# A change to a kernel

A Trainium2 kernel in raw Bass. Each change is traced through the code before it is run; then its result is given, and at the end why.

## The inputs

From the reference program:

~~~python
kernel_name = 'mk_flamingo_gated_d2_seqx_r8_a7bb2d'
~~~

The reference program's inputs, by name, type and shape:

~~~text
x: float32 [64, 64, 256]
ctx_2048: float32 [64, 64, 256]
g_xattn: float32 [2]
g_ffn: float32 [2]
L0_xattn_q_w: float32 [256, 2048]
L0_xattn_q_b: float32 [2048]
L0_xattn_k_w: float32 [256, 2048]
L0_xattn_k_b: float32 [2048]
L0_xattn_v_w: float32 [256, 2048]
L0_xattn_v_b: float32 [2048]
L0_xattn_ki_w: float32 [256, 2048]
L0_xattn_ki_b: float32 [2048]
L0_xattn_vi_w: float32 [256, 2048]
L0_xattn_vi_b: float32 [2048]
L0_xattn_o_w: float32 [2048, 256]
L0_xattn_o_b: float32 [256]
L0_xattn_nq_s: float32 [2048]
L0_xattn_nkt_s: float32 [2048]
L0_xattn_nki_s: float32 [2048]
L0_ffn_W: float32 [256, 256]
L0_ffn_b: float32 [256]
L0_ffn_lora_A: float32 [8, 16, 256]
L0_ffn_lora_B: float32 [8, 256, 16]
L0_ffn_gate_w: float32 [8, 256]
L0_ffn_gate_b: float32 [8]
L1_ffn_A: float32 [8, 64, 256]
L1_ffn_Bw: float32 [8, 256, 64]
L1_ffn_Wg: float32 [8, 256]
~~~

## The kernel

This version passes the check below. Parts that the changes do not touch are left out, as marked.

~~~python
from contextlib import ExitStack
import concourse.bass as bass
from concourse import mybir
F32 = mybir.dt.float32
F32R = mybir.dt.float32r
I32 = mybir.dt.int32
ALU = mybir.AluOpType
ACT = mybir.ActivationFunctionType
AXX = mybir.AxisListType.X
P = 128
BATCH, SEQ, D = 64, 64, 256
H, HD = 16, 128
INNER = H * HD
PAIRS = H // 2
DC = D // P
# ... lines 16 to 32 left out
        self.sem, self.per = sem, per
    def count(self, g, i):
        return g * self.per + (i + 1)
    def wait(self, eng, g, i):
        if not isinstance(g, int) or self.count(g, i) > 0:
            eng.wait_ge(self.sem, self.count(g, i))
class Chain:
    def __init__(self, eng, sem):
        self.eng, self.sem, self.base, self.n = eng, sem, 0, 0
    def start(self, base):
        self.base, self.n = base, 0
    def mark(self, ins):
        self.n += 1
        ins.then_inc(self.sem, 1)
    def wait(self):
        self.eng.wait_ge(self.sem, self.base + self.n)
    def link(self, ins):
        self.mark(ins)
        self.wait()
def rsqrt_guess(dve, chain, y, t, v):
    chain.link(dve.tensor_scalar(t.bitcast(I32), v.bitcast(I32), 1, None, ALU.logical_shift_right))
    chain.link(dve.tensor_scalar(y.bitcast(I32), t.bitcast(I32), -1.0, float(RSQRT_SEED), ALU.mult, ALU.add))
def rsqrt_newton(dve, chain, y, t, v, steps):
    for _ in range(steps):
        chain.link(dve.tensor_tensor(t, y, y, ALU.mult))
        chain.link(dve.scalar_tensor_tensor(out=t, in0=t, scalar=-0.5, in1=v, op0=ALU.mult, op1=ALU.mult))
        chain.link(dve.scalar_tensor_tensor(out=y, in0=t, scalar=1.5, in1=y, op0=ALU.add, op1=ALU.mult))
def moments(dve, chain, moment, var_eps, stats):
    for t in range(NT):
        chain.mark(dve.bn_aggr(moment[:, t, :], stats[:, t, :]))
    chain.wait()
    chain.link(dve.tensor_scalar(var_eps, moment[:, :, 1], LN_EPS, None, ALU.add))
def is_body(b, n):
    return isinstance(b, int) and b == n
def identity(pool, sem, ident):
    pool.memset(ident, 0.0).then_inc(sem, 1)
    pool.wait_ge(sem, 1)
    pool.affine_select(out=ident, in_=ident, compare_op=ALU.not_equal, fill=1.0, base=0,
                       pattern=[[-1, P]], channel_multiplier=1).then_inc(sem, 1)
IDENT_READY = 2
BSQ_READY = 2
PREP_USES = 2 + 2 * 10
# ... lines 75 to 81 stand in the diff
    return last
def layers(nc, stack, x, ctx, g_xattn, g_ffn, q_w, q_b, ki_w, ki_b, vi_w, vi_b, o_w, o_b, nq_s, nki_s,
           lora_w, b0, lora_a, lora_b, gate_w, gate_b, exp_a, exp_b, wg1, out, v_dram, o_dram, c_dram):
    x_t = x.rearrange("b s d -> (b s) d").rearrange("(g t p) d -> g p t d", g=NG, p=P)
    c_t = ctx.rearrange("b s d -> (b s) d").rearrange("(g t p) d -> g p t d", g=NG, p=P)
    c_pairs = ctx.rearrange("(g q t b) s d -> t q g b s d", g=NG, q=2, t=2)
    out_t = out.rearrange("b s d -> (b s) d").rearrange("(g t p) d -> g p t d", g=NG, p=P)
    def sb(name, shape, dt=F32):
        return stack.enter_context(nc.sbuf_tensor(name, shape, dt))
    def both(name, shape):
        return sb(name + "_hi", shape, F32R), sb(name + "_lo", shape, F32R)
    def sem(name):
        return stack.enter_context(nc.semaphore(name))
    def signal(name, per):
        return Signal(sem(name), per)
    ident = sb("ident", [P, P])
    ones = sb("ones", [P, P])
    tg = sb("tg", [P, 4])
    tgh = sb("tgh", [P, 1])
    obias = sb("obias", [P, D])
    bias0 = sb("bias0", [P, D])
    gbias = sb("gbias", [P, E0])
    prefer = sb("prefer", [P, NT, E0])
    vecs = sb("vecs", [P, 5 * H])
    qscale = sb("qscale", [P, H])
    qbias = sb("qbias", [P, H])
    bsq = sb("bsq", [P, 2, H])
    beta = sb("beta", [P, 2])
    gram = sb("gram", [P, 2, DC, D + 1])
    w_hi = {n: sb(f"{n}_hi", [P, DC, INNER], F32R) for n in "qk"}
    w_lo = {n: sb(f"{n}_lo", [P, DC, INNER], F32R) for n in "qk"}
    sv = sb("sv", [P, 2, 2, DC, 2 * HD], F32R)
    so = sb("so", [P, 2, 2, 2, D], F32R)
    xin = sb("xin", [P, NT, D])
    cin = sb("cin", [P, NT, D])
    xs = sb("xs", [P, DC, GT])
    cs = sb("cs", [P, DC, GT])
    xres = sb("xres", [P, NT, D])
    stats = sb("stats", [P, NT, 6])
# ... lines 121 to 132 left out
    with ExitStack() as early:
        raw = [early.enter_context(nc.sbuf_tensor(f"raw{i}", [P, INNER], F32)) for i in range(4)]
# ... lines 135 to 143 left out
    pt = sb("pt", [P, 2, 2, P])
# ... lines 145 to 148 left out
    with ExitStack() as early:
        wt = early.enter_context(nc.sbuf_tensor("wt", [P, H, D + 1], F32))
# ... lines 151 to 156 left out
    with ExitStack() as early:
        vraw = early.enter_context(nc.sbuf_tensor("vraw", [P, DC, INNER], F32))
# ... lines 159 to 173 left out
    ct = sb("ctf", [P, DC, GT])
    with ExitStack() as early:
        xa = early.enter_context(nc.sbuf_tensor("xa", [P, NT, C0 + E0], F32))
        xg = early.enter_context(nc.sbuf_tensor("xg", [P, NT, C0], F32))
        xgt = (early.enter_context(nc.sbuf_tensor("xgt_hi", [P, GT], F32R)),
               early.enter_context(nc.sbuf_tensor("xgt_lo", [P, GT], F32R)))
    with ExitStack() as early:
        hmt = (early.enter_context(nc.sbuf_tensor("hmt_hi", [P, 2, CT1, P], F32R)),
               early.enter_context(nc.sbuf_tensor("hmt_lo", [P, 2, CT1, P], F32R)))
    th = sb("th", [P, B_NT, DC, D])
    stats2 = sb("stats2", [P, NT, 6])
    moment2 = sb("moment2", [P, NT, 2])
    var_eps2 = sb("var_eps2", [P, NT])
    ntmp2 = sb("ntmp2", [P, NT])
    rstd2 = sb("rstd2", [P, NT])
    shift2 = sb("shift2", [P, NT])
    lg0 = sb("lg0", [P, NT, E0])
    work = sb("work", [P, NT, E0])
    pick = [sb(f"pick{i}", [P, NT, E0]) for i in range(2)]
    top = sb("top", [P, 2, NT])
    best = sb("best", [P, NT])
    gexp = sb("gexp", [P, NT])
    gw = sb("gw", [P, 2, NT])
    gates = sb("gates", [P, NT, E0])
    csum = sb("csum", [P, NT])
    lg1 = sb("lg1", [P, NT, E1])
    ex1 = sb("ex1", [P, NT, E1])
    coef = sb("coef", [P, NT, E1])
    gt = sb("gt", [E1, GT])
    banks = [stack.enter_context(nc.psum_tensor(f"bank{i}", [P, 512], F32)) for i in range(8)]
    o_ps, pj_ps, at_ps, pv_ps, side = banks[0:2], banks[2:4], banks[4], banks[5], banks[6:8]
    s_ident = sem("s_ident")
    s_ones = sem("s_ones")
    s_vec = sem("s_vec")
    s_gate = sem("s_gate")
    s_bias = sem("s_bias")
    s_obias = sem("s_obias")
    s_tanh = sem("s_tanh")
# ... lines 212 to 218 stand in the diff
    s_chain = sem("s_chain")
    s_vraw = sem("s_vraw")
    s_oraw = sem("s_oraw")
    s_vhi = sem("s_vhi")
    s_vlo = sem("s_vlo")
    s_ohi = sem("s_ohi")
    s_olo = sem("s_olo")
    s_vkept = [sem(f"s_vkept{i}") for i in range(2)]
    s_okept = [sem(f"s_okept{i}") for i in range(2)]
    s_late = sem("s_late")
    late_full = signal("late_full", 7)
    late_hi = signal("late_hi", 7)
    late_lo = signal("late_lo", 7)
    sv_in = [signal(f"sv_in{i}", 16 * PAIRS // 2) for i in range(2)]
    so_in = [signal(f"so_in{i}", 16 * PAIRS // 2) for i in range(2)]
    xin_in = signal("xin_in", 16)
    cin_in = signal("cin_in", 64)
    xres_in = signal("xres_in", 16)
    xres_ready = signal("xres_ready", 1)
    scales_ready = signal("scales_ready", 1)
    xn_ready = signal("xn_ready", 1)
    tr_full = signal("tr_full", NT)
    tr_read = signal("tr_read", NT)
    gr_full = signal("gr_full", NT)
    gr_read = signal("gr_read", 2 * NT)
    diag_ready = signal("diag_ready", 1)
    rk_full = signal("rk_full", 1)
    rr_ready = signal("rr_ready", 1)
    split_hi = signal("split_hi", 2)
    split_lo = signal("split_lo", 2)
    pj_full = signal("pj_full", 3 * H)
    pj_read = signal("pj_read", 3 * H)
    qk_full = signal("qk_full", H)
    l_ready = signal("l_ready", H)
    e_ready = signal("e_ready", H)
    p_ready = signal("p_ready", H)
    pt_full = signal("pt_full", H)
    pt_ready = [signal(f"pt_ready{i}", H) for i in range(2)]
# ... lines 257 to 327 left out
    for (name, i, _, read), bank in FIRST:
        HOME[name, i, 0] = banks[bank], newest[bank]
        newest[bank] = read, 0, i
    for b in range(NG):
        for name, i, part, read in SIDE:
            if part in parts_of(b):
                bank = 6 + count % 2
                HOME[name, i, b + GROUP[part]] = banks[bank], newest[bank]
# ... lines 336 to 348 left out
    for g, uses, where in END:
        for (name, i, _, read), bank in zip(uses, where):
            HOME[name, i, g] = banks[bank], newest[bank]
# ... lines 352 to 358 left out
    def turned_rows(g, t):
        if g >= NEXT:
            return [v["q"][:, 0, t * C1:(t + 1) * C1].rearrange("p (k n) -> p k n", k=CT1) for v in (w_hi, w_lo)]
# ... lines 362 to 407 left out
    def attention_parts(g, h):
        return [v["k"][:, 0, 0:GT] for v in (w_hi, w_lo)] if (g, h) == (LAST, H - 2) else [ao_hi, ao_lo]
# ... lines 410 to 415 left out
    def _(sp):
# ... lines 417 to 460 left out
            return c_dram[g] if isinstance(g, int) else c_dram[bass.ds(g, 1)].rearrange("g p n -> p (g n)")
        def keep_context(g):
            dst = turned_view(g)
            sp.wait_ge(tr_read.sem, tr_read.count(g, NT - 1))
            sp.dma_start(dst, cs[:, :, :].rearrange("p c n -> p (c n)")).then_inc(cs_kept.sem, 16)
        def load_context(g):
            if is_body(g, 0):
                sp.wait_ge(s_olo, PAIRS)
            else:
                sp.wait_ge(att_full.sem, att_full.count(g - 1, 1))
                sp.wait_ge(csum_ready.sem, csum_ready.count(g - 1, 0))
            sp.dma_start(cin2[:, :, :], view(c_t, g)).then_inc(cin2_in.sem, 16)
            src = turned_view(g)
            sp.wait_ge(cs_kept.sem, cs_kept.count(g, 15))
            sp.dma_start(ct[:, :, :].rearrange("p c n -> p (c n)"), src).then_inc(ctf_in.sem, 16)
        def load_residual(g):
            x2_ready.wait(sp, g - 1, 1)
            sp.dma_start(xres[:, :, :], view(x_t, g)).then_inc(xres_in.sem, 16)
        def store(g):
            sp.wait_ge(y_ready.sem, y_ready.count(g, 1))
            sp.dma_start(view(out_t, g), x2[:, :, :]).then_inc(out_sent.sem, 16)
        def store_half(g, j):
            sp.wait_ge(y_ready.sem, y_ready.count(g, j))
            sp.dma_start(out_t[g][:, 2 * j:2 * j + 2, :], tokens(g)[:, 2 * j:2 * j + 2, :]).then_inc(out_sent.sem, 16)
        def body(b):
            for h in range(1, H, 2):
                fetch_outputs(b, (h - 1) // 2)
                if h + 3 < H:
                    fetch_values(b, (h + 3) // 2, h)
                elif not is_body(b, NG - 1):
                    fetch_values(b, (h + 3 - H) // 2, h)
                if h == 7 and not is_body(b, 1):
                    store(b - 2)
                if h == 9 and not is_body(b, NG - 1):
                    keep_context(b + 1)
                if h == 11:
                    load_residual(b)
                if h == 13 and b + 2 < NG:
# ... lines 499 to 510 stand in the diff
        sp.dma_start(vraw[:, :, :], vi_w.rearrange("(c p) n -> p c n", p=P)).then_inc(s_vraw, 16)
        sp.dma_start(tg[:, 0:2], g_xattn.partition_broadcast(P)).then_inc(s_gate, 16)
        sp.dma_start(tg[:, 2:4], g_ffn.partition_broadcast(P)).then_inc(s_gate, 16)
        sp.dma_start(obias[:, :], o_b.partition_broadcast(P)).then_inc(s_bias, 16)
        sp.dma_start(bias0[:, :], b0.partition_broadcast(P)).then_inc(s_bias, 16)
        sp.dma_start(gbias[:, :], gate_b.partition_broadcast(P)).then_inc(s_bias, 16)
        load_residual(0)
        sp.dma_start(oraw[:, :, :], o_w.rearrange("(h p) d -> p h d", h=H)).then_inc(s_oraw, 16)
        keep_context(0)
        load_inputs(1)
        keep_values(0)
        keep_values(1)
        for h in range(H):
            if h % 2:
                keep_outputs((h - 1) // 2)
                if h == 9:
                    keep_context(1)
                if h == 13:
                    load_inputs(2)
            elif h:
                if h // 2 + 1 < PAIRS:
                    keep_values(h // 2 + 1)
                if h == H - 4:
                    load_late()
            if h >= H - 3 and h % 2:
                fetch_values(0, (h + 3 - H) // 2, h)
        load_context(0)
        body(1)
        for b in range(2, NG - 1):
            body(b)
        body(NG - 1)
        store(NEXT)
        store_half(LAST, 0)
        store_half(LAST, 1)
        out_sent.wait(sp, LAST, 31)
    @block.gpsimd
    def _(pool):
        identity(pool, s_ident, ident[:, :])
        pool.memset(ones[:, :], 1.0).then_inc(s_ones, 1)
# ... lines 550 to 560 stand in the diff
            for t in range(NT):
                last = pool.tensor_tensor(xres[:, t, :], xres[:, t, :], obias[:, :], ALU.add)
            last.then_inc(xres_ready.sem, 1)
        def with_mixture_bias(s):
            pool.wait_ge(xn1_ready.sem, xn1_ready.count(s, 0))
            if s == LAST:
                pool.wait_ge(xn_half[0], 1)
            for t in range(NT):
                last = pool.tensor_tensor(xres[:, t, :], xres[:, t, :], bias0[:, :], ALU.add)
            last.then_inc(x1b_ready.sem, 1)
        def with_context_sum(s):
            pool.wait_ge(xn2_ready.sem, xn2_ready.count(s, 0))
            if s == LAST:
                pool.wait_ge(xn_half[1], 1)
            pool.wait_ge(csum_ready.sem, csum_ready.count(s, 0))
            for t in range(NT):
                x = tokens(s)[:, t, :]
                last = pool.tensor_tensor(x, x, csum[:, t:t + 1].to_broadcast([P, D]), ALU.add)
            last.then_inc(x2c_ready.sem, 1)
        def body(b):
            with_mixture_bias(b - 1)
            with_context_sum(b - 1)
            if not is_body(b, NG):
                with_output_bias(b)
        with_output_bias(0)
        body(1)
        for b in range(2, NG - 1):
            body(b)
        body(NG - 1)
        body(NG)
    @block.scalar
    def _(act):
# ... lines 593 to 599 stand in the diff
            if p == 0:
                act.wait_ge(s_vraw, 16)
            if p >= 2:
                act.wait_ge(pj_full.sem, pj_full.count(0, 3 * (2 * p - 3) + 1))
                act.wait_ge(s_vkept[p % 2], 16 * (p // 2))
            act.activation(v_half(sv, p, 0), vraw[:, :, 2 * p * HD:2 * (p + 1) * HD], ACT.Copy).then_inc(s_vhi, 1)
        def output_high(p):
            if p == 0:
                act.wait_ge(s_oraw, 16)
            if p >= 2:
                act.wait_ge(o_full.sem, o_full.count(0, 2 * p - 3))
                act.wait_ge(s_okept[p % 2], 16 * (p // 2))
            act.activation(v_half(so, p, 0), oraw[:, 2 * p:2 * p + 2, :], ACT.Copy).then_inc(s_ohi, 1)
        def normalise(g):
            act.wait_ge(scales_ready.sem, scales_ready.count(g, 0))
            for t in range(NT):
                last = act.activation(xin[:, t, :], xin[:, t, :], ACT.Identity, scale=rstd[:, t:t + 1],
                                      bias=shift[:, t:t + 1])
            last.then_inc(xn_ready.sem, 1)
        def transposed(g, t):
            act.wait_ge(tr_full.sem, tr_full.count(g, t))
            if t == 0:
                cs_kept.wait(act, g - 1, 15)
            b = bank_of("tr", t, g)
            act.activation(xs[:, :, t * P:(t + 1) * P], b[:, 0:D].rearrange("p (c n) -> p c n", c=DC), ACT.Copy)
            act.activation(cs[:, :, t * P:(t + 1) * P],
                           b[:, D:2 * D].rearrange("p (c n) -> p c n", c=DC), ACT.Copy).then_inc(tr_read.sem, 1)
        def split_context(g):
            act.wait_ge(tr_read.sem, tr_read.count(g, NT - 1))
            pj_full.wait(act, g - 1, 3 * (H - 1) + 1)
            act.activation(ct_hi[:, :, :], cs[:, :, :], ACT.Copy).then_inc(split_hi.sem, 1)
        def split_tokens(g):
            pj_full.wait(act, g - 1, 3 * (H - 1) + 2)
            act.activation(xt_hi[:, :, :], xs[:, :, :], ACT.Copy).then_inc(split_hi.sem, 1)
        def attn_hi(g, h):
            act.wait_ge(pv_full.sem, pv_full.count(g, h))
            act.activation(attention_parts(g, h)[0][:, :], attention_bank(g, h)[:, :], ACT.Identity,
                           bias=vecs[:, 4 * H + h % H:4 * H + h % H + 1]).then_inc(ao_hi_ready.sem, 1)
        def exps(g, h):
# ... lines 639 to 646 left out
        def project(g, h, j):
# ... lines 648 to 652 left out
            elif j == 1:
# ... lines 654 to 748 left out
        def step(b, h):
            main = live(b, h)
            share(b, h, "a")
            if live(b, h - ATT_LAG):
                attn_hi(b, h - ATT_LAG)
# ... lines 754 to 759 left out
            if live(b, h - 1):
                exps(b, h - 1)
            if main:
                project(b, h, 1)
                if h == H - 1 and not is_body(b, NG - 1):
                    split_context(b + 1)
            share(b, h, "d")
            if main:
                project(b, h, 2)
                if h == H - 1 and not is_body(b, NG - 1):
                    split_tokens(b + 1)
            share(b, h, "e")
        def end():
            later_normalise(LAST, 0, xres, xn1_ready, (2, 3))
            for j in range(2):
                turned(LAST, "xt1", j, xt1_full, x2t[0], xt1_hi_ready)
            for t in range(NT):
                mixture_rows(LAST, t)
            for t in range(NT):
                expert_high(NEXT, t)
            gate_exp(LAST)
            gated_high(LAST)
            later_normalise(LAST, 1, tokens(LAST), xn2_ready, (2, 3))
            for j in range(B_NT):
                affinity(LAST, j)
            later_normalise(LAST, 2, tokens(LAST), xn3_ready, (2, 3))
            for j in range(2):
                turned(LAST, "xt3", j, xt3_full, x2t[0], xt3_hi_ready)
            turned_gates(LAST)
            expert_exp(LAST)
            for t in range(NT):
                expert_high(LAST, t)
        high_part(0)
        high_part(1)
        high_part(2)
        normalise(0)
        transposed(0, 0)
        transposed(0, 1)
# ... lines 798 to 811 stand in the diff
            step(0, h)
        for h in range(H):
            step(1, h)
        for b in range(2, NG - 1):
            for h in range(H):
                step(b, h)
        for h in range(H):
            step(LAST, h)
        exps(LAST, H - 1)
        attn_hi(LAST, H - 3)
        prob_copy(LAST, H - 2)
        expert_exp(NEXT)
        attn_hi(LAST, H - 2)
        prob_copy(LAST, H - 1)
        attn_hi(LAST, H - 1)
# ... lines 827 to 850 stand in the diff
                                     wt[:, h, c * P:D + 1], start=h == 0, stop=h == H - 1)
                if f == 3:
                    last.then_inc(s_prep, 1)
        def take(name, j, g):
            bank, before = HOME[name, j, g]
            if before is not None:
                read, group, i = before
                read.wait(pe, group, i)
            return bank
        def transposes(b, t):
            g, dst = b + 1, take("tr", t, b + 1)
            if t == 0:
                pe.wait_ge(xn_ready.sem, xn_ready.count(g, 0))
                pe.wait_ge(cin_in.sem, cin_in.count(g, 63))
                split_lo.wait(pe, g - 1, 1)
            for n, src in enumerate((xin, cin)):
                for c in range(DC):
                    last = pe.transpose(dst[:, (2 * n + c) * P:(2 * n + c + 1) * P], src[:, t, c * P:(c + 1) * P],
                                        ident[:, :])
            last.then_inc(tr_full.sem, 1)
        def gram_products(b, t):
            g = b + 1
            pe.wait_ge(tr_read.sem, tr_read.count(g, t))
            for n, src in enumerate((xs, cs)):
                dst = take("gr", 2 * t + n, g)
                for c in range(DC):
                    last = pe.matmul(dst[:, c * P:D + 1], src[:, c, t * P:(t + 1) * P],
                                     gram[:, n, c, c * P:D + 1], start=c == 0, stop=c == DC - 1)
            last.then_inc(gr_full.sem, 1)
        def norms(b):
            dst = take("rk", 0, b + 1)
            pe.wait_ge(diag_ready.sem, diag_ready.count(b + 1, 0))
            pe.matmul(dst[:, :], ones[:, :], diag[:, :, :].rearrange("p t n -> p (t n)"),
                      start=True, stop=True).then_inc(rk_full.sem, 1)
        def prob_transpose(g, h):
            pe.wait_ge(p_ready.sem, p_ready.count(g, h))
            if (g, h) == (LAST, H - 2):
                pj_read.wait(pe, g, 3 * H - 2)
# ... lines 889 to 891 left out
            for q in range(2):
                last = pe.transpose(bank[:, q * P:(q + 1) * P],
                                    prob[:, 2 * q:2 * q + 2, :].rearrange("p t l -> p (t l)"), ident[:, :])
# ... lines 895 to 946 left out
        def project(g, h, j):
# ... lines 948 to 952 left out
            for c in range(DC):
                last = three(pe, b[:, :], (w_hi[n][:, c, cols], w_lo[n][:, c, cols]), (hi[:, c, :], lo[:, c, :]),
                             start=c == 0, stop=c == DC - 1)
            last.then_inc(pj_full.sem, 1)
        def turned(s, name, j, src, full):
            dst = take(name, j, s)
            for t in range(2):
                for c in range(DC):
                    last = pe.transpose(dst[:, (t * DC + c) * P:(t * DC + c + 1) * P],
                                        src[:, 2 * j + t, c * P:(c + 1) * P], ident[:, :])
# ... lines 963 to 970 left out
        def gated_rows(s):
            dst = take("xg", 0, s)
            pe.wait_ge(xg_ready.sem, xg_ready.count(s, 0))
            for t in range(NT):
                last = pe.transpose(dst[:, t * P:(t + 1) * P], xg[:, t, :], ident[:, :])
# ... lines 976 to 989 left out
        def affinity(s, t):
# ... lines 991 to 993 left out
            elif s == LAST or t == 0:
# ... lines 995 to 1021 left out
        def gate_logits(s):
            dst = take("lg", 0, s)
            pe.wait_ge(gt_ready.sem, gt_ready.count(s, 0))
            for t in range(NT):
                last = pe.transpose(dst[:, t * E1:(t + 1) * E1], gt[:, t * P:(t + 1) * P], ident[0:E1, 0:E1])
# ... lines 1027 to 1033 left out
        def expert_turned(s, t):
            dst, rows = take("hm", t, s), chosen(s, t)
            pe.wait_ge(hm_ready.sem, hm_ready.count(s, t))
            for k in range(CT1):
                last = pe.transpose(dst[:, k * P:(k + 1) * P], rows[:, k * P:(k + 1) * P], ident[:, :])
# ... lines 1039 to 1048 left out
        def late_turned(u):
# ... lines 1050 to 1052 left out
            for src, rows, at in late_uses[u][0]:
                last = pe.transpose(dst[:, at:at + rows], src, ident[0:rows, 0:rows])
# ... lines 1055 to 1115 left out
        def step(b, h):
# ... lines 1117 to 1119 left out
            if live(b, h - ATT_LAG):
                attend(b, h - ATT_LAG)
# ... lines 1122 to 1162 left out
            for t in range(NT):
                last = mixture_lora(LAST, dst[t // 2], t)
                if t % 2:
                    last.then_inc(lora_full.sem, 1)
            awake(take("aff", 0, LAST), 4)
            pe.wait_ge(x2_ready.sem, x2_ready.count(LAST, 1))
            awake(take("aff", 0, LAST), 14)
            pe.wait_ge(scales[1].sem, scales[1].count(LAST, 0))
            awake(take("aff", 0, LAST), 3)
            for t in range(NT):
                affinity(LAST, t)
            for j in range(2):
                second_attention(LAST, j)
            for j in range(2):
                expert_out(NEXT, j)
            pe.wait_ge(scales[2].sem, scales[2].count(LAST, 0))
            awake(take("xt3", 0, LAST), 3)
            pe.wait_ge(xn_half[2], 1)
            turned(LAST, "xt3", 0, xn, xt3_full)
            pe.wait_ge(xn3_ready.sem, xn3_ready.count(LAST, 0))
            turned(LAST, "xt3", 1, xn, xt3_full)
            awake(take("gt", 0, LAST), 4)
            turned_gates(LAST)
            expert_rows(LAST, 0)
            gate_logits(LAST)
            expert_rows(LAST, 1)
            expert_rows(LAST, 2)
            expert_turned(LAST, 0)
            expert_rows(LAST, 3)
            expert_turned(LAST, 1)
            expert_out(LAST, 0, (0,))
            expert_turned(LAST, 2)
            expert_out(LAST, 0, (1,))
            expert_turned(LAST, 3)
            expert_out(LAST, 1)
        pe.wait_ge(s_ident, IDENT_READY)
        pe.wait_ge(s_vec, 80)
        pe.transpose(banks[TURN_BANKS][:, 0:5 * H], vrow[:, :], ident[0:5 * H, 0:5 * H]).then_inc(s_prep, 1)
        pe.wait_ge(s_ones, 1)
# ... lines 1202 to 1229 stand in the diff
        for t in range(NT):
            gram_products(-1, t)
        for h in range(H):
            if h == ATT_LAG:
                pe.wait_ge(s_ptzero, 1)
            step(0, h)
        for h in range(H):
            step(1, h)
        for b in range(2, NG - 1):
            for h in range(H):
                step(b, h)
        for h in range(H):
            step(LAST, h)
        scores(LAST, H - 1)
        gate_logits(NEXT)
        output(LAST, H - 4)
        attend(LAST, H - 3)
        prob_transpose(LAST, H - 2)
        attend(LAST, H - 2)
        prob_transpose(LAST, H - 1)
        output(LAST, H - 3)
        attend(LAST, H - 1)
        output(LAST, H - 2)
        output(LAST, H - 1)
        end()
    @block.vector
    def _(dve):
        chain = Chain(dve, s_chain)
        use = [0]
        def prepared(bank):
            use[0] += 1
            dve.wait_ge(s_prep, use[0])
            return banks[bank]
# ... lines 1263 to 1278 stand in the diff
                              v_half(sv, p, 0).bitcast(F32), ALU.subtract).then_inc(s_vlo, 1)
        def output_low(p):
            dve.wait_ge(s_ohi, p + 1)
            dve.tensor_tensor(v_half(so, p, 1), oraw[:, 2 * p:2 * p + 2, :], v_half(so, p, 0).bitcast(F32),
                              ALU.subtract).then_inc(s_olo, 1)
        def gram_copies(n):
            b = prepared(TURN_BANKS)
            dve.tensor_copy(gram[:, n, 0, 0:P], b[:, 0:P])
            dve.tensor_scalar(gram[:, n, 0, P:D + 1], b[:, P:D + 1], 2.0, None, ALU.mult).then_inc(s_prepev, 1)
            b = prepared(TURN_BANKS + 1)
            dve.tensor_copy(gram[:, n, 1, P:D], b[:, P:D])
            dve.tensor_scalar(gram[:, n, 1, D:D + 1], b[:, D:D + 1], 2.0, None, ALU.mult).then_inc(s_prepev, 1)
        def tile_stats(g):
            dve.wait_ge(xin_in.sem, xin_in.count(g, 15))
            for t in range(NT):
                chain.mark(dve.bn_stats(stats[:, t, :], xin[:, t, :]))
        def tile_variances():
            chain.wait()
            moments(dve, chain, moment, var_eps[:, :], stats)
            rsqrt_guess(dve, chain, rstd[:, :], nt_t[:, :], var_eps[:, :])
        def tile_scales():
            rsqrt_newton(dve, chain, rstd[:, :], nt_t[:, :], var_eps[:, :], 3)
            dve.scalar_tensor_tensor(out=shift[:, :], in0=moment[:, :, 0], scalar=-1.0, in1=rstd[:, :],
                                     op0=ALU.mult, op1=ALU.mult).then_inc(scales_ready.sem, 1)
        def gram_sums(g, t):
            dve.wait_ge(gr_full.sem, gr_full.count(g, t))
            if t > 0:
                dve.wait_ge(gr_read.sem, gr_read.count(g, 2 * t - 1))
            for n, src in enumerate((xin, cin)):
                b = bank_of("gr", 2 * t + n, g)
                dve.tensor_tensor_reduce(gram_j[:, n, :], b[:, 0:D], src[:, t, :], 1.0, b[:, D:D + 1], ALU.mult,
                                         ALU.add, sums[:, n * NT + t:n * NT + t + 1]).then_inc(gr_read.sem, 1)
        def square_norms(g):
            dve.wait_ge(gr_read.sem, gr_read.count(g, 2 * NT - 1))
            for n in range(2):
                half = slice(n * NT, (n + 1) * NT)
                chain.mark(dve.tensor_scalar(sums_b[:, half], sums[:, half], beta[:, n:n + 1],
                                             1.0 / INNER, ALU.add, ALU.mult))
# ... lines 1317 to 1320 left out
        def norm_factors():
            rsqrt_newton(dve, chain, rqk[:, :], nqk_t[:, :], sums_b[:, :], 2)
            for t in range(NT):
                last = dve.tensor_scalar(diag[:, t, :], ident[:, :], rqk[:, NT + t:NT + t + 1], None, ALU.mult)
# ... lines 1325 to 1334 left out
        def split(g, n):
            lo, hi, src = ((ct_lo, ct_hi, cs), (xt_lo, xt_hi, xs))[n]
            dve.wait_ge(split_hi.sem, split_hi.count(g, n))
            dve.tensor_tensor(lo[:, :, :], src[:, :, :], hi[:, :, :].bitcast(F32),
                              ALU.subtract).then_inc(split_lo.sem, 1)
# ... lines 1340 to 1342 left out
        def attn_lo(g, h):
# ... lines 1344 to 1346 left out
            dve.scalar_tensor_tensor(out=lo[:, :], in0=attention_bank(g, h)[:, :], scalar=vecs[:, v:v + 1],
                                     in1=hi[:, :].bitcast(F32), op0=ALU.add,
                                     op1=ALU.subtract).then_inc(ao_ready.sem, 1)
# ... lines 1350 to 1381 left out
        def turned_low(s, name, j, hi_ready, ready):
            dve.wait_ge(hi_ready.sem, hi_ready.count(s, j))
            hi, lo = [feature_major(v, j) for v in x2t]
            dve.tensor_tensor(lo, token_major(bank_of(name, j, s)), hi.bitcast(F32), ALU.subtract).then_inc(ready.sem, 1)
# ... lines 1386 to 1401 left out
        def mixture_choice(s):
# ... lines 1403 to 1407 left out
            dve.tensor_tensor(best[:, :], top[:, 1, :], top[:, 0, :], ALU.subtract).then_inc(gap_ready.sem, 1)
# ... lines 1409 to 1421 left out
        def gated_low(s):
            dve.wait_ge(xgt_hi_ready.sem, xgt_hi_ready.count(s, 0))
            dve.tensor_tensor(xgt[1][:, :], bank_of("xg", 0, s)[:, :], xgt[0][:, :].bitcast(F32),
                              ALU.subtract).then_inc(xgt_ready.sem, 1)
# ... lines 1426 to 1438 left out
        def expert_choice(s):
            dve.wait_ge(lg1_read.sem, lg1_read.count(s, 0))
            first_of_largest(coef[:, :, :], top[:, 0, :], pick[0][:, :, :])
            dve.tensor_tensor(lg1[:, :, :], coef[:, :, :], wide(top[:, 0, :]), ALU.subtract).then_inc(lg1_ready.sem, 1)
# ... lines 1443 to 1453 left out
        def expert_low(s, t):
            dve.wait_ge(hmt_hi_ready.sem, hmt_hi_ready.count(s, t))
            hi, lo = [v.rearrange("p k n -> p (k n)") for v in turned_rows(s, t)]
            dve.tensor_tensor(lo, bank_of("hm", t, s)[:, :], hi.bitcast(F32), ALU.subtract).then_inc(hmt_ready.sem, 1)
        def late_low(u):
            dve.wait_ge(late_hi.sem, late_hi.count(0, u))
            for at, n, dst in late_uses[u][1]:
                end = dve.tensor_tensor(dst[1], bank_of("late", u, 0)[:, at:at + n], dst[0].bitcast(F32), ALU.subtract)
# ... lines 1462 to 1573 left out
        def step(b, h):
# ... lines 1575 to 1581 left out
            if live(b, h - ATT_LAG):
                attn_lo(b, h - ATT_LAG)
# ... lines 1584 to 1610 left out
            mixture_choice(LAST)
            mixture_weights(LAST)
            gated_low(LAST)
            dve.wait_ge(x1b_ready.sem, x1b_ready.count(LAST, 0))
            for j in range(2):
                residual(LAST, "lora", j, lora_full, tg[:, 2:3], xres, x2_ready)
            dve.wait_ge(x2_ready.sem, x2_ready.count(LAST, 1))
            scales_at_once(LAST, 1, x)
            for t in range(NT):
                expert_low(NEXT, t)
            dve.wait_ge(x2c_ready.sem, x2c_ready.count(LAST, 0))
            for j in range(2):
                residual(LAST, "att", j, att_full, tgh[:, 0:1], x, x3_ready)
            dve.wait_ge(x3_ready.sem, x3_ready.count(LAST, 1))
            scales_at_once(LAST, 2, x)
            for j in range(2):
                residual(NEXT, "y", j, y_full, tg[:, 3:4], x2, y_ready)
            for j in range(2):
                turned_low(LAST, "xt3", j, xt3_hi_ready, xt3_ready)
            expert_logits(LAST)
            expert_choice(LAST)
            expert_scale(LAST)
            chosen_expert(LAST, 0)
            chosen_expert(LAST, 1)
            expert_low(LAST, 0)
            chosen_expert(LAST, 2)
            expert_low(LAST, 1)
            chosen_expert(LAST, 3)
            expert_low(LAST, 2)
            residual(LAST, "y", 0, y_full, tg[:, 3:4], x, y_ready)
            expert_low(LAST, 3)
            residual(LAST, "y", 1, y_full, tg[:, 3:4], x, y_ready)
        dve.tensor_copy(vecs[:, :], prepared(TURN_BANKS)[:, 0:5 * H]).then_inc(s_prepev, 1)
        dve.wait_ge(s_prepev, 1)
        chain.mark(dve.tensor_tensor(bsq[:, 0, :], vecs[:, 0:H], vecs[:, 0:H], ALU.mult))
        chain.mark(dve.tensor_tensor(bsq[:, 1, :], vecs[:, 3 * H:4 * H], vecs[:, 3 * H:4 * H], ALU.mult))
        assert chain.n == BSQ_READY
        chain.link(dve.tensor_tensor(qscale[:, :], vecs[:, H:2 * H], vecs[:, 2 * H:3 * H], ALU.mult))
        chain.mark(dve.tensor_tensor(qbias[:, :], vecs[:, 0:H], qscale[:, :], ALU.mult))
# ... lines 1650 to 1671 stand in the diff
        value_low(0)
        gram_sums(0, 2)
        gram_sums(0, 3)
# ... lines 1675 to 1688 stand in the diff
                step(b, h)
        probabilities(LAST, H - 2)
        logits(LAST, H - 1)
        expert_logits(NEXT)
        expert_choice(NEXT)
        prob_copy(LAST, H - 2)
        attn_lo(LAST, H - 3)
        probabilities(LAST, H - 1)
        attn_lo(LAST, H - 2)
        prob_copy(LAST, H - 1)
        expert_scale(NEXT)
        attn_lo(LAST, H - 1)
        end()
_INS = ["x", "ctx_2048", "g_xattn", "g_ffn", "L0_xattn_q_w", "L0_xattn_q_b", "L0_xattn_ki_w", "L0_xattn_ki_b",
        "L0_xattn_vi_w", "L0_xattn_vi_b", "L0_xattn_o_w", "L0_xattn_o_b", "L0_xattn_nq_s", "L0_xattn_nki_s",
        "L0_ffn_W", "L0_ffn_b", "L0_ffn_lora_A", "L0_ffn_lora_B", "L0_ffn_gate_w", "L0_ffn_gate_b",
        "L1_ffn_A", "L1_ffn_Bw", "L1_ffn_Wg"]
def build(nc, a, out):
    v_dram = nc.dram_tensor("v_scratch", (PAIRS, P, 2 * DC * 2 * HD), F32, kind="Internal").ap()
    o_dram = nc.dram_tensor("o_scratch", (PAIRS, P, 2 * 2 * D), F32, kind="Internal").ap()
    c_dram = nc.dram_tensor("c_scratch", (NG, P, DC * GT), F32, kind="Internal").ap()
    with ExitStack() as stack:
        layers(nc, stack, a["x"], a["ctx_2048"], a["g_xattn"], a["g_ffn"],
               *(a["L0_xattn_" + n] for n in ("q_w", "q_b", "ki_w", "ki_b", "vi_w", "vi_b", "o_w", "o_b",
                                              "nq_s", "nki_s")),
               *(a["L0_ffn_" + n] for n in ("W", "b", "lora_A", "lora_B", "gate_w", "gate_b")),
               *(a["L1_ffn_" + n] for n in ("A", "Bw", "Wg")), out, v_dram, o_dram, c_dram)
def kernel(**inputs):
    import numpy as _np
    import concourse.bacc as _bacc
    from concourse import mybir as _mybir
    from concourse.bass_utils import run_bass_kernel_spmd as _run
    nc = _bacc.Bacc("TRN2", target_bir_lowering=False, num_devices=1, dynamic_dma_scratch_size=DMA_SCRATCH)
    arrays, args = {}, {}
    for name in _INS:
        a = _np.ascontiguousarray(inputs[name])
        arrays[f"in_{name}_dram"] = a
        args[name] = nc.dram_tensor(f"in_{name}_dram", a.shape, _mybir.dt.from_np(a.dtype), kind="ExternalInput").ap()
    out = nc.dram_tensor("out_dram", (BATCH, SEQ, D), F32, kind="ExternalOutput").ap()
    build(nc, args, out)
    return _run(nc, [arrays], core_ids=[0]).results[0]["out_dram"]
~~~

## The check

Each version is built for the chip and then run in the instruction-level simulator with its race detector on. The run must end, and the outputs must be finite and agree with the reference within bounds. A version can fail by a data race, a semaphore race, a deadlock, NaN or inf, wrong values, a read of memory that it has not written, or a refusal by the build. The simulator fills memory that was never written with NaN and refuses most reads of bytes that still belong to an earlier tile.

## Change 1, to the kernel above

~~~diff
--- before.py
+++ after.py
@@ -75,7 +75,7 @@
 TURN_BANKS = 4
 TURN_LAG, ATT_LAG, OUT_LAG = 2, 3, 4
 POINTS = "abcde"
-DVE_LOWS, POOL_LOWS = (0, 3), (1, 2)
+LOWS = 4
 def three(pe, out, lhs, rhs, start, stop, **kw):
     for n, (a, b) in enumerate(((0, 0), (0, 1), (1, 0))):
         last = pe.matmul(out, lhs[a], rhs[b], start=start and n == 0, stop=stop and n == 2, **kw)
@@ -212,7 +212,7 @@
     s_raw = [sem(f"s_raw{i}") for i in range(4)]
     s_first = sem("s_first")
     s_whi = sem("s_whi")
-    s_wlo = {"dve": sem("s_wlo_dve"), "pool": sem("s_wlo_pool")}
+    s_wlo = sem("s_wlo")
     s_prep = sem("s_prep")
     s_prepev = sem("s_prepev")
     s_ptzero = sem("s_ptzero")
@@ -499,12 +499,11 @@
                     load_inputs(b + 2)
                 if h == 15:
                     load_context(b)
-        for c in range(DC):
-            sp.dma_start(raw[c][:, 0:INNER // 4], q_w[c * P:(c + 1) * P, 0:INNER // 4]).then_inc(s_first, 16)
+        sp.dma_start(raw[0][:, 0:INNER // 2], q_w[0:P, 0:INNER // 2]).then_inc(s_first, 16)
         for j, v in enumerate((q_b, nq_s, nki_s, ki_b, vi_b)):
             sp.dma_start(vrow[j * H:(j + 1) * H, :], v.rearrange("(h d) -> h d", h=H)).then_inc(s_vec, 16)
-        for c in range(DC):
-            sp.dma_start(raw[c][:, INNER // 4:], q_w[c * P:(c + 1) * P, INNER // 4:]).then_inc(s_raw[c], 16)
+        sp.dma_start(raw[0][:, INNER // 2:], q_w[0:P, INNER // 2:]).then_inc(s_raw[0], 16)
+        sp.dma_start(raw[1][:, :], q_w[P:2 * P, :]).then_inc(s_raw[1], 16)
         load_inputs(0)
         for c in range(DC):
             sp.dma_start(raw[2 + c][:, :], ki_w[c * P:(c + 1) * P, :]).then_inc(s_raw[2 + c], 16)
@@ -550,11 +549,6 @@
         for e in range(E0):
             pool.memset(prefer[:, :, e:e + 1], float(E0 - e)).then_inc(s_ones, 1)
         pool.memset(pt[:, :, :], 0.0).then_inc(s_ptzero, 1)
-        for i in POOL_LOWS:
-            n, c = "qk"[i // 2], i % 2
-            pool.wait_ge(s_whi, i + 1)
-            pool.tensor_tensor(w_lo[n][:, c, :], raw[i][:, :], w_hi[n][:, c, :].bitcast(F32),
-                               ALU.subtract).then_inc(s_wlo["pool"], 1)
         pool.wait_ge(s_obias, 1)
         def with_output_bias(b):
             pool.wait_ge(xres_in.sem, xres_in.count(b, 15))
@@ -593,7 +587,7 @@
         def high_part(i):
             n, c = "qk"[i // 2], i % 2
             if i == 0:
-                act.wait_ge(s_first, 32)
+                act.wait_ge(s_first, 16)
             act.wait_ge(s_raw[i], 16)
             act.activation(w_hi[n][:, c, :], raw[i][:, :], ACT.Copy).then_inc(s_whi, 1)
         def value_high(p):
@@ -798,14 +792,13 @@
         high_part(3)
         transposed(0, 2)
         transposed(0, 3)
-        act.wait_ge(s_wlo["pool"], 1)
+        act.wait_ge(s_wlo, 2)
         split_context(0)
-        act.wait_ge(s_wlo["dve"], 1)
         split_tokens(0)
         value_high(0)
         value_high(1)
-        act.wait_ge(s_wlo["dve"], len(DVE_LOWS))
-        act.wait_ge(s_wlo["pool"], len(POOL_LOWS))
+        act.wait_ge(s_wlo, LOWS)
+        act.wait_ge(s_ptzero, 1)
         act.wait_ge(s_gate, 32)
         act.activation(tg[:, :], tg[:, :], ACT.Tanh).then_inc(s_tanh, 1)
         for h in range(H):
@@ -827,24 +820,23 @@
         end()
     @block.tensor
     def _(pe):
-        def turn_weight(n, f):
-            for c in range(DC):
-                i, j = 2 * n + c, 2 * f + c
-                if f == 0 and n == 0:
-                    pe.wait_ge(s_first, 32)
-                elif f <= 1:
-                    pe.wait_ge(s_raw[i], 16)
-                if j >= TURN_BANKS:
-                    pe.wait_ge(s_prepev, 2 + 10 * n + j - TURN_BANKS + 1)
-                elif n == 1:
-                    pe.wait_ge(s_prepev, 2 + j + TURN_BANKS + 1)
-                b = banks[j % TURN_BANKS]
-                for k in range(4):
-                    h = 4 * f + k
-                    last = pe.transpose(b[:, k * P:(k + 1) * P], raw[i][:, h * P:(h + 1) * P], ident[:, :])
-                last.then_inc(s_prep, 1)
+        def turn_weight(n, c, f):
+            i, j = 2 * n + c, TURN_BANKS * c + f
+            if f == 0 and i > 0:
+                pe.wait_ge(s_raw[i], 16)
+            if i == 0 and f == 0:
+                pe.wait_ge(s_first, 16)
+            if i == 0 and f == 2:
+                pe.wait_ge(s_raw[0], 16)
+            if i > 0:
+                pe.wait_ge(s_prepev, 2 + 10 * n + j - TURN_BANKS + 1 if c else 2 + TURN_BANKS + f + 1)
+            b = banks[f]
+            for k in range(4):
+                h = 4 * f + k
+                last = pe.transpose(b[:, k * P:(k + 1) * P], raw[i][:, h * P:(h + 1) * P], ident[:, :])
+            last.then_inc(s_prep, 1)
         def gram_matrix(n, f):
-            pe.wait_ge(s_prepev, 2 + 10 * n + 2 * f + 2)
+            pe.wait_ge(s_prepev, 2 + 10 * n + TURN_BANKS + f + 1)
             for c in range(DC):
                 for h in range(4 * f, 4 * f + 4):
                     last = pe.matmul(banks[TURN_BANKS + c][:, c * P:D + 1], wt[:, h, c * P:(c + 1) * P],
@@ -1202,28 +1194,25 @@
         pe.wait_ge(s_chain, BSQ_READY)
         pe.matmul(banks[TURN_BANKS + 1][:, 0:2 * H], ones[:, :], bsq[:, :, :].rearrange("p n h -> p (n h)"),
                   start=True, stop=True).then_inc(s_prep, 1)
-        turn_weight(0, 0)
-        turn_weight(0, 1)
-        gram_matrix(0, 0)
-        turn_weight(0, 2)
-        gram_matrix(0, 1)
-        turn_weight(0, 3)
-        gram_matrix(0, 2)
-        gram_matrix(0, 3)
+        for f in range(4):
+            turn_weight(0, 0, f)
+        turn_weight(0, 1, 0)
+        for f in range(4):
+            if f < 3:
+                turn_weight(0, 1, f + 1)
+            gram_matrix(0, f)
         transposes(-1, 0)
         transposes(-1, 1)
-        turn_weight(1, 0)
-        turn_weight(1, 1)
+        for f in range(4):
+            turn_weight(1, 0, f)
         transposes(-1, 2)
         transposes(-1, 3)
-        gram_matrix(1, 0)
-        turn_weight(1, 2)
-        gram_matrix(1, 1)
-        turn_weight(1, 3)
-        gram_matrix(1, 2)
-        gram_matrix(1, 3)
-        pe.wait_ge(s_wlo["dve"], len(DVE_LOWS))
-        pe.wait_ge(s_wlo["pool"], len(POOL_LOWS))
+        turn_weight(1, 1, 0)
+        for f in range(4):
+            if f < 3:
+                turn_weight(1, 1, f + 1)
+            gram_matrix(1, f)
+        pe.wait_ge(s_wlo, LOWS)
         pe.wait_ge(s_prepev, PREP_USES - 2)
         project(0, 0, 0)
         pe.wait_ge(s_prepev, PREP_USES)
@@ -1263,16 +1252,14 @@
         def bias_column(n):
             v = (0, 3)[n] * H
             dve.tensor_copy(wt[:, :, D:D + 1], vecs[:, v:v + H].unsqueeze(2))
-        def weight_copies(f):
-            for c in range(DC):
-                b = prepared((2 * f + c) % TURN_BANKS)
-                dve.tensor_copy(wt[:, 4 * f:4 * f + 4, c * P:(c + 1) * P],
-                                b[:, :].rearrange("p (h n) -> p h n", h=4)).then_inc(s_prepev, 1)
+        def weight_copy(c, f):
+            dve.tensor_copy(wt[:, 4 * f:4 * f + 4, c * P:(c + 1) * P],
+                            prepared(f)[:, :].rearrange("p (h n) -> p h n", h=4)).then_inc(s_prepev, 1)
         def low_part(i):
             n, c = "qk"[i // 2], i % 2
             dve.wait_ge(s_whi, i + 1)
             dve.tensor_tensor(w_lo[n][:, c, :], raw[i][:, :], w_hi[n][:, c, :].bitcast(F32),
-                              ALU.subtract).then_inc(s_wlo["dve"], 1)
+                              ALU.subtract).then_inc(s_wlo, 1)
         def value_low(p):
             dve.wait_ge(s_vhi, p + 1)
             dve.tensor_tensor(v_half(sv, p, 1), vraw[:, :, 2 * p * HD:2 * (p + 1) * HD],
@@ -1650,22 +1637,29 @@
         dve.tensor_reduce(beta[:, :], prepared(TURN_BANKS + 1)[:, 0:2 * H].rearrange("p (n h) -> p n h", n=2), AXX,
                           ALU.add).then_inc(s_prepev, 1)
         bias_column(0)
-        for f in range(3):
-            weight_copies(f)
+        for f in range(4):
+            weight_copy(0, f)
+        weight_copy(1, 0)
+        weight_copy(1, 1)
         tile_stats(0)
-        weight_copies(3)
+        weight_copy(1, 2)
         tile_variances()
         tile_scales()
+        weight_copy(1, 3)
         low_part(0)
+        low_part(1)
         gram_copies(0)
         bias_column(1)
-        weight_copies(0)
-        weight_copies(1)
+        for f in range(4):
+            weight_copy(0, f)
+        weight_copy(1, 0)
+        weight_copy(1, 1)
+        low_part(2)
+        weight_copy(1, 2)
         low_part(3)
-        weight_copies(2)
+        weight_copy(1, 3)
         split(0, 0)
         split(0, 1)
-        weight_copies(3)
         gram_copies(1)
         gram_sums(0, 0)
         gram_sums(0, 1)
@@ -1675,14 +1669,13 @@
         square_norms(0)
         norm_factors()
         value_low(1)
+        dve.wait_ge(s_ptzero, 1)
         dve.wait_ge(s_tanh, 1)
         dve.wait_ge(s_bias, 48)
         dve.tensor_scalar(obias[:, :], obias[:, :], tg[:, 0:1], None, ALU.mult).then_inc(s_obias, 1)
         chain.mark(dve.tensor_scalar(bias0[:, :], bias0[:, :], tg[:, 2:3], None, ALU.mult))
         chain.link(dve.tensor_scalar(tgh[:, :], tg[:, 1:2], 0.5, None, ALU.mult))
         for h in range(H):
-            if h == ATT_LAG:
-                dve.wait_ge(s_ptzero, 1)
             step(0, h)
         for b in range(1, NG):
             for h in range(H):
~~~

### Trace

1. Hunks in order.
- Constants: `DVE_LOWS, POOL_LOWS` become `LOWS = 4`.
- Semaphores: the two `s_wlo` become one.
- SP: `q_w` rows 0..127 load as two column halves (`s_first`, `s_raw[0]`); rows 128..255 load whole (`s_raw[1]`).
- Pool: lows 1 and 2 removed.
- ACT: `s_first` 16; `s_wlo` 2 before `split_context(0)`; then `LOWS` and a new `s_ptzero` wait.
- PE: `turn_weight(n, c, f)` uses bank f, with new `s_prepev` numbers; `gram_matrix` has a new wait; the sequence is reordered.
- DVE: `weight_copy(c, f)`, all four `low_part`s, new order, `s_ptzero` moved earlier.

2. Does each reader of `raw` wait for its bytes? `turn_weight(0,0,f)` reads columns 512f..512f+511. Trips f=0,1 read 0..1023, which is `INNER // 2`, behind `s_first` 16. Trip f=2 waits `s_raw[0]` 16 and f=3 follows it. `turn_weight(0,1,0)` has i=1 and waits `s_raw[1]`; for n=1, i=2 and i=3 wait at f=0. `high_part(0)` waits `s_first` 16 and `s_raw[0]` 16, so both halves. `high_part(1)` waits `s_raw[1]`, which now covers the whole row block. Each of these semaphores has one DMA of 16, so no partial sum of two DMAs can satisfy a wait. The DMA of the second half and the PE read of the first touch disjoint bytes.

3. The `s_prep` numbering. PE: use 1 on bank 4, use 2 on bank 5, then (0,0,0..3) are uses 3..6 on banks 0..3, and (0,1,0..3) are uses 7..10 on banks 0..3. `gram_matrix` increments only at f=3, once per c: uses 11 and 12 on banks 4 and 5. DVE calls `prepared` in the order vecs (4), beta (5), (0,0..3), (1,0), (1,1), (1,2), (1,3), then `gram_copies(0)` on 4 and 5. Banks and numbers match. For n=1: (0,f) are 13..16, (1,f) are 17..20, gram 21 and 22. DVE runs the same order. Total 22 equals `PREP_USES`.

4. Is a bank rewritten while DVE still reads it? The Trainium skill's page on PSUM says any two engines in the same bank and quadrant at once collide, so each rewrite needs a wait.
- (0,0,f): first use of banks 0..3, no wait needed.
- (0,1,f): j=4+f, wait 2+0+f+1 = 3+f; `weight_copy(0,f)` is increment 3+f.
- (1,0,f): c=0, wait 2+4+f+1 = 7+f; `weight_copy(1,f)` of n=0 is 7+f.
- (1,1,f): wait 13+f, the copy of (0,f) for n=1.
- Banks 4 and 5: gram(0,0) waits 7, past 1 and 2; gram(1,0) waits 17, past 11 and 12.
All agree.

5. Are the `wt` bytes ready for `gram_matrix`? It waits 2+10n+4+f+1: 7..10 and 17..20. At 7+f, (0,0..3) and (1,0..f) are copied, so heads 4f..4f+3 have both column halves. `bias_column(0)` precedes these copies on DVE. `bias_column(1)` and the n=1 copies overwrite `wt` only after `gram_copies(0)` waited for `s_prep` 12, the last gram matmul. Accumulation groups stay in banks 4 and 5; interleaved transposes write banks 0..3, so no start flag clears their bits.

6. Could the input transposes share banks 0..5 with this work? The `FIRST` table is left out. Under the passing order `transposes(-1, 0)` came right after `gram_matrix(0, 3)`, and its home there is unchanged. The n=1 weight turns still use four banks at the same place between input transposes 1 and 2, so occupancy at those points is the same. `project(0,0,0)` follows `s_prepev` 20, when banks 0..3 are drained, and gram products follow 22.

7. The low parts. `low_part(i)` waits `s_whi` i+1; ACT issues parts 0,1,2,3 in that order. DVE calls them 0,1,2,3, each incrementing `s_wlo`. So `s_wlo >= 2` means the low parts of raw 0 and 1 are done. The old waits asked for exactly those two before the two splits, consistent with split buffers reusing these rows; the allocation is left out. Could ACT overwrite rows PE still transposes? All n=0 turns precede `transposes(-1, 0)` on PE, and ACT has waited `tr_full` for tile 3; the skill's page on TensorE says matmuls complete in program order. PE reads `w_lo` only after `s_wlo` 4. Operands in `low_part` are the same kind DVE already handled: SBUF inputs over all 128 partitions.

8. Which orderings went with the Pool block? The ACT wait on both Pool lows also implied that the `pt` memset was done. It is replaced by `act.wait_ge(s_ptzero, 1)` before the step loop. DVE waits for `s_ptzero` before its loop, earlier than before, and PE keeps its wait at `ATT_LAG`. `prefer` memsets precede the `pt` memset on Pool, and DVE's readers of `prefer` come later than that same wait. `s_ones` is still awaited by PE. Pool's next work is gated by `s_obias`, as before.

9. Is there a cycle? `tile_scales` needs only `s_prep` 9, reached by PE before any input transpose. ACT's `normalise(0)` follows high parts 0..2, which depend on DMAs alone. PE then meets `turn_weight(1,0,3)`, waiting 10; DVE gives it after `tile_scales`, needing use 10 only. DVE's lows 0 and 1 wait `s_whi` 2. `gram_copies(0)` needs gram(0,3), which waits 10.

10. Second half of the same question. DVE copy (1,0) for n=1 needs use 17, after `transposes(-1, 3)`; that may need ACT's evacuations, which wait for no low part before `transposed(0, 3)`. ACT's `s_wlo` 2 was produced earlier by DVE. Copy (1,1), use 18, is issued by PE before gram(1,0), so no hold. (1,2) follows gram(1,0), waiting 17; (1,3) follows gram(1,1), waiting 18, done. Splits wait `split_hi`, needing only `s_wlo` 2. ACT's `LOWS` wait needs DVE lows 2 and 3, both before the splits. The later `value_low(0)` needs `value_high(0)`, which needs `s_vraw` only. No cycle.

11. DVE same-engine hazards: `tile_stats` marks are followed by `chain.wait()` in `tile_variances`; moving one copy between them changes nothing in the chain count. New neighbours (`weight_copy(1,3)`, `low_part(1)`, `low_part(2)`) read no bytes that a preceding DVE instruction wrote. `s_prepev`, `s_wlo` and `s_chain` each have DVE as sole incrementer. No use of the old dictionary keys or of `weight_copies` remains in the printed code.

12. Weighing. No fault was found. The riskiest new access is `turn_weight(1, 0, f)` rewriting bank f, closed by the wait `2 + TURN_BANKS + f + 1` matching `weight_copy(1, f)`. Next is the `pt` ordering, closed by the added `s_ptzero` waits. What remains is risk in the unseen aliasing and `FIRST` table. The forecast is a pass.

Verdict before the run: it passes the check (chance of passing: 90 in 100).

### Result

The version passed the check.

## Why change 1 passed

A near version failed with a data race:

~~~text
RaceCondition: Single-core race (core 0)
WRITE(pt) without proper synchronization with prior op WRITE(pt) which is Pool instruction #17, but this WRITE is only synchronized with Pool instructions through #8.
Prior Instruction I-505 :  PL Memset out=[dt.float32@pt_set:[[512, 128], [1, 512]]] mode=Const constant=0  update:S[s_ptzero]++1
Current Instruction I-14276 : DVE TensorCopy wait:S[pt_full]>=1 out=[dt.float32@pt_set+32832:[[512, 64], [128, 4], [1, 64]]] in=[dt.float32@bank5_set+32768:[[512, 64], [1, 256]]]  update:S[pt_ready1]++1
~~~

From that version to this one:

~~~diff
--- before.py
+++ after.py
@@ -799,4 +799,5 @@
         value_high(1)
         act.wait_ge(s_wlo, LOWS)
+        act.wait_ge(s_ptzero, 1)
         act.wait_ge(s_gate, 32)
         act.activation(tg[:, :], tg[:, :], ACT.Tanh).then_inc(s_tanh, 1)
@@ -1669,4 +1670,5 @@
         norm_factors()
         value_low(1)
+        dve.wait_ge(s_ptzero, 1)
         dve.wait_ge(s_tanh, 1)
         dve.wait_ge(s_bias, 48)
@@ -1675,6 +1677,4 @@
         chain.link(dve.tensor_scalar(tgh[:, :], tg[:, 1:2], 0.5, None, ALU.mult))
         for h in range(H):
-            if h == ATT_LAG:
-                dve.wait_ge(s_ptzero, 1)
             step(0, h)
         for b in range(1, NG):
~~~

The weak spot is `pt`. Pool zeroes it with a memset that increments `s_ptzero`; ACT and DVE later fill parts of it. Before the change, the memset preceded the Pool low parts in Pool's order. ACT waited for `s_wlo["pool"]` before the Tanh that increments `s_tanh`, and DVE waited for `s_tanh` before its steps. That chain ordered the memset before DVE's copies without naming it. Removing the Pool lows cuts the chain.

The near version kept, on DVE, only the `if h == ATT_LAG` wait, with `ATT_LAG` 3 (PE keeps its own wait at the same step). Its message names the pair: the Pool memset I-505 and the DVE TensorCopy I-14276, which waits `pt_full` >= 1 and updates `pt_ready1`. DVE was synchronised with Pool only through #8, while the memset is #17. The copy of the first head's probabilities therefore likely stands in a step before 3 (`TURN_LAG` is 2; the body is left out).

The present version puts `dve.wait_ge(s_ptzero, 1)` ahead of the whole loop, so every DVE write in the steps follows the memset. `act.wait_ge(s_ptzero, 1)` does the same for ACT; whether that line alone would suffice through `s_tanh` was not run. The deciding rule, from the code and the message: a write to `pt` needs a wait that covers the memset, by the memset's own increment or through a chain such as the old one.

On a chip. No chip run of this version is shown, and a pass in the simulator leaves that open.

The trace in hindsight. The forecast was right. Step 8 decided it: it saw that the wait on the Pool lows had also covered the `pt` memset and named both new `s_ptzero` waits. It did not follow the old path to DVE through `s_tanh`, nor ask whether the wait at `ATT_LAG` came too late. The recount agrees: uses 3 to 10, 11 and 12, 13 to 20, 21 and 22; bank waits 3+f, 7+f and 13+f; gram waits 7 to 10 and 17 to 20. Steps 6 and 7 rested partly on the left-out `FIRST` table and allocations; the pass settles those doubts for the simulator only.

To carry over. When work is moved off an engine and its semaphore waits go with it, list the earlier instructions on that engine which those waits also covered, and check that each consumer waits for them before its first access, not merely somewhere in its loop.
